# A change to a kernel

A Trainium2 kernel in raw Bass. Each change is traced through the code before it is run; then its result is given, and at the end why.

## The inputs

From the reference program:

~~~python
kernel_name = 'mk_seq_postln_d1_jaxref_r4_920df3'
_drawn_inputs = setup_inputs
def setup_inputs(seed: int=0):
    np.random.seed(seed)
    _w = jnp.asarray
    def _L0_attn_setup():
        import jax, jax.numpy as jnp
        import numpy as np
        B, T, C, H = (2, 512, 256, 16)
        HS = C // H
        def _rope_cos_sin(t, hs):
            pos = jnp.arange(t, dtype=jnp.float32)[:, None]
            i = jnp.arange(1, hs // 2 + 1, dtype=jnp.float32)[None]
            theta = 1.0 / 10000.0 ** (2.0 * (i - 1.0) / hs)
            ang = pos * theta
            return (jnp.cos(ang), jnp.sin(ang))
        def _apply_rope(u, cos, sin):
            u2 = u.reshape(*u.shape[:-1], HS // 2, 2)
            x0, x1 = (u2[..., 0], u2[..., 1])
            c = cos[None, None]
            s = sin[None, None]
            r0 = x0 * c - x1 * s
            r1 = x0 * s + x1 * c
            return jnp.stack([r0, r1], axis=-1).reshape(u.shape)
        key = jax.random.key(seed)
        ks = jax.random.split(key, 5)
        return {'x': jax.random.normal(ks[0], (B, T, C), dtype=jnp.float32), 'W_qkv': jax.random.normal(ks[1], (C, 3 * C), dtype=jnp.float32) * 0.02, 'b_qkv': jax.random.normal(ks[2], (3 * C,), dtype=jnp.float32) * 0.02, 'W_proj': jax.random.normal(ks[3], (C, C), dtype=jnp.float32) * 0.02, 'b_proj': jax.random.normal(ks[4], (C,), dtype=jnp.float32) * 0.02}
    _L0_attn_in = _L0_attn_setup()
    def _L0_ffn_setup():
        import jax, jax.numpy as jnp
        import numpy as np
        B, S, D = (4, 512, 256)
        E = 8
        DFF = 1024
        CAP_FACTOR = 1.25
        key = jax.random.key(seed)
        ks = jax.random.split(key, 4)
        std_gate = float(np.sqrt(0.1 / D))
        inputs = jax.random.normal(ks[0], (B, S, D), dtype=jnp.float32)
        gate_w = jax.random.normal(ks[1], (E, D), dtype=jnp.float32) * std_gate
        w1 = jax.random.normal(ks[2], (E, D, DFF), dtype=jnp.float32) * (1.0 / np.sqrt(D))
        b1 = jnp.zeros((E, DFF), dtype=jnp.float32)
        w2 = jax.random.normal(ks[3], (E, DFF, D), dtype=jnp.float32) * (1.0 / np.sqrt(DFF))
        b2 = jnp.zeros((E, D), dtype=jnp.float32)
        return {'inputs': inputs, 'gate_w': gate_w, 'w1': w1, 'b1': b1, 'w2': w2, 'b2': b2}
    _L0_ffn_in = _L0_ffn_setup()
    _d = {'L0_attn_x': _L0_attn_in['x'], 'L0_attn_W_qkv': _L0_attn_in['W_qkv'], 'L0_attn_b_qkv': _L0_attn_in['b_qkv'], 'L0_attn_W_proj': _L0_attn_in['W_proj'], 'L0_attn_b_proj': _L0_attn_in['b_proj'], 'L0_ffn_gate_w': _L0_ffn_in['gate_w'], 'L0_ffn_w1': _L0_ffn_in['w1'], 'L0_ffn_b1': _L0_ffn_in['b1'], 'L0_ffn_w2': _L0_ffn_in['w2'], 'L0_ffn_b2': _L0_ffn_in['b2']}
    _x0 = _d['L0_attn_x']
    _d['L0_attn_x'] = jax.random.normal(jax.random.fold_in(jax.random.key(seed), 1), (2, 2048, 256), dtype=_x0.dtype)
    del _x0
    return _d
def setup_inputs(seed=0):
    import zlib
    import numpy as np
    out = dict(_drawn_inputs(seed))
    spreads = {'L0_ffn_b1': (0.0, 0.569), 'L0_ffn_b2': (0.0, 0.406)}
    factors = {'L0_attn_W_qkv': 6.14, 'L0_attn_b_qkv': 4.281, 'L0_attn_W_proj': 3.342}
    for name, (base, spread) in spreads.items():
        noise = np.random.default_rng([zlib.crc32(name.encode()), seed]).standard_normal(out[name].shape)
        drawn = base * np.exp(spread * noise) if base else spread * noise
        out[name] = jnp.asarray(drawn.astype(out[name].dtype))
    for name, factor in factors.items():
        out[name] = (out[name] * factor).astype(out[name].dtype)
    return out
~~~

## The kernel

This version passes the check below. Parts that the changes do not touch are left out, as marked.

~~~python
import math
from contextlib import ExitStack
import numpy as np
import concourse.bass as bass
from concourse import mybir
F32 = mybir.dt.float32
BF16 = mybir.dt.bfloat16
F32R = mybir.dt.float32r
U32 = mybir.dt.uint32
ALU = mybir.AluOpType
ACT = mybir.ActivationFunctionType
AX = mybir.AxisListType
P = 128
B, T, C, H = 2, 2048, 256, 16
HS = C // H
KT = C // P
E, DFF = 8, 1024
CAP = math.ceil(1.25 * B * T / E)
CHUNK = 512
NCH = T // CHUNK
TPC = CHUNK // P
QKG = 2 * C // P
SCALE = 1.0 / math.sqrt(HS)
EPS = 1e-5
TERMS = [(0, 0), (0, 1), (1, 0), (1, 1), (0, 2), (2, 0)]
NTERM = len(TERMS)
SROWS = NTERM * HS
NPIECE = 3
KROWS = SROWS + NPIECE
HPU = 4
NG = H // HPU
UNITS = B * NG
VW = 2 * HS
LOWEST = -3.0e38
def in_register(engine, value):
    return value if isinstance(value, int) else engine.to_reg(value)
def project_qkv(nc, x, wqk, wv, bqk, bv2, rope_cos, rope_sin, ident, no_rows, pieces_d, v_d, slots_d):
    with ExitStack() as ctx:
        def sb(name, shape, dt=F32):
            return ctx.enter_context(nc.sbuf_tensor(name, shape, dt))
        def ps(name, shape, dt=F32):
            return ctx.enter_context(nc.psum_tensor(name, shape, dt))
        def sem(name):
            return ctx.enter_context(nc.semaphore(name))
# ... lines 45 to 90 left out
        def _(sp):
            for semaphore in primed:
                sp.sem_inc(semaphore, 1)
            def load_x(b, c):
                k = 2 * b + c // 2
                sp.wait_ge(x_turned[c % 2], 1 + k)
                sp.dma_start(xin[c % 2][:], x[b, c]).then_inc(x_loaded[c % 2], 16)
            def store(b, c):
                done = (NCH * b + c + 1)
                cols = slice(c * CHUNK, (c + 1) * CHUNK)
                sp.wait_ge(v_ready, 1 + 2 * done)
                sp.dma_start(v_d[b, c], vt[c % 2][:].rearrange("p t h w -> p t (h w)")).then_inc(v_stored[c % 2], 16)
                for n, (ready, piece) in enumerate(((hi_ready, hi), (mid_ready, mid), (low_ready, low))):
                    sp.wait_ge(ready, QKG * done)
                    sp.dma_start(pieces_d[b, n, :, :, cols], piece[c % 2][:]).then_inc(pieces_stored[c % 2], 16)
            sp.dma_start(id_s[:], ident).then_inc(id_loaded, 16)
            sp.dma_start(xin[0][:], x[0, 0]).then_inc(x_loaded[0], 16)
            sp.dma_start(wqk_s[:], wqk).then_inc(wqk_loaded, 16)
            sp.dma_start(bqk_s[:], bqk).then_inc(wqk_loaded, 16)
            for part, cols in enumerate((slice(0, CHUNK), slice(CHUNK, T))):
                sp.dma_start(cos_s[:, cols], rope_cos[:, cols]).then_inc(rope_loaded[part], 16)
                sp.dma_start(sin_s[:, cols], rope_sin[:, cols]).then_inc(rope_loaded[part], 16)
                if part == 0:
                    sp.dma_start(wv_s[:], wv).then_inc(wv_loaded, 16)
                    sp.dma_start(bv_s[:], bv2).then_inc(wv_loaded, 16)
                    sp.dma_start(xin[1][:], x[0, 1]).then_inc(x_loaded[1], 16)
            with sp.Fori(0, B - 1) as b:
                for c in range(NCH):
                    if c + 2 < NCH:
                        load_x(b, c + 2)
                    else:
                        load_x(b + 1, c + 2 - NCH)
                    store(b, c)
            sp.dma_start(slots_d, no_rows).then_inc(slots_filled, 16)
            for c in range(NCH):
                if c + 2 < NCH:
                    load_x(B - 1, c + 2)
                store(B - 1, c)
            sp.wait_ge(slots_filled, 16)
            for i in range(2):
                sp.wait_ge(pieces_stored[i], 1 + 16 * NPIECE * B * NCH // 2)
                sp.wait_ge(v_stored[i], 1 + 16 * B * NCH // 2)
        @block.tensor
        def _(pe):
            pe.wait_ge(id_loaded, 16)
            def turn(b, c):
                i, n = c % 2, NCH * b + c
                pe.wait_ge(x_loaded[i], 16 * (2 * b + c // 2 + 1))
                pe.wait_ge(xT_ready, 1 + KT * n)
                for kt in range(KT):
                    for t in range(TPC):
                        last = nc.tensor.transpose(psT[:, kt, t * P:(t + 1) * P],
                                                   xin[i][:, t, kt * P:(kt + 1) * P], id_s[:])
                last.then_inc(x_turned[i], 1)
            def project_qk(b, c):
                i, n = c % 2, NCH * b + c
                pe.wait_ge(xT_ready, 1 + KT * (n + 1))
                pe.wait_ge(raw_ready, 1 + QKG * n)
                for g in range(QKG):
                    for kt in range(KT):
                        last = nc.tensor.matmul(psP[:, g, :], wqk_s[:, kt, g * P:(g + 1) * P], xT[i][:, kt, :],
                                                start=(kt == 0), stop=(kt == KT - 1))
                    last.then_inc(qk_projected, 1)
            def project_v(b, c):
                i, n = c % 2, NCH * b + c
                pe.wait_ge(v_ready, 1 + 2 * n)
                for t in range(TPC):
                    for kt in range(KT):
                        last = nc.tensor.matmul(psV[:, t, :], xT[i][:, kt, t * P:(t + 1) * P], wv_s[:, kt, :],
                                                start=(kt == 0), stop=(kt == KT - 1))
                    if t % 2:
                        last.then_inc(v_projected, 1)
            def batch(b, last_one):
                for c in range(NCH):
                    project_qk(b, c)
                    if c + 1 < NCH:
                        turn(b, c + 1)
                    elif not last_one:
                        turn(b + 1, 0)
                    project_v(b, c)
            turn(0, 0)
            pe.wait_ge(wqk_loaded, 32)
            pe.wait_ge(wv_loaded, 32)
            with pe.Fori(0, B - 1) as b:
                batch(b, False)
            batch(B - 1, True)
        @block.scalar
        def _(act):
            def turn(b, c):
                i = c % 2
                act.wait_ge(x_turned[i], 1 + 2 * b + c // 2 + 1)
                for kt in range(KT):
                    nc.scalar.activation(xT[i][:, kt, :], psT[:, kt, :], ACT.Copy).then_inc(xT_ready, 1)
            def evacuate(b, c, g):
                i, n = c % 2, NCH * b + c
                act.wait_ge(qk_projected, QKG * n + g + 1)
                nc.scalar.activation(raw[i][:, g, :], psP[:, g, :], ACT.Identity,
                                     bias=bqk_s[:, g:g + 1]).then_inc(raw_ready, 1)
            def cut_hi(b, c, g):
                i, n = c % 2, NCH * b + c
                if g == 0:
                    act.wait_ge(pieces_stored[i], 1 + 16 * NPIECE * (2 * b + c // 2))
                act.wait_ge(roped, QKG * n + g + 1)
                nc.scalar.activation(hi[i][:, g, :], raw[i][:, g, :], ACT.Copy).then_inc(hi_ready, 1)
            def cut_mid(b, c, g):
                i, n = c % 2, NCH * b + c
                act.wait_ge(rest_ready, QKG * n + g + 1)
                nc.scalar.activation(mid[i][:, g, :], rots[i][:, g, :], ACT.Copy).then_inc(mid_ready, 1)
            def batch(b, last_one):
                for c in range(NCH):
                    evacuate(b, c, 0)
                    for g in range(QKG):
                        if g + 1 < QKG:
                            evacuate(b, c, g + 1)
                        elif c + 1 < NCH:
                            turn(b, c + 1)
                        elif not last_one:
                            turn(b + 1, 0)
                        cut_hi(b, c, g)
                        if g:
                            cut_mid(b, c, g - 1)
                    cut_mid(b, c, QKG - 1)
            turn(0, 0)
            act.wait_ge(wqk_loaded, 32)
            with act.Fori(0, B - 1) as b:
                batch(b, False)
            batch(B - 1, True)
        @block.vector
        def _(dve):
            for i in range(2):
                nc.vector.memset(vt[i][:], 1.0).then_inc(ones_set, 1)
            dve.wait_ge(ones_set, 2)
            dve.wait_ge(wv_loaded, 32)
            swap = [r ^ 1 for r in range(32)]
            def rope(b, c, g):
                i, n, cols = c % 2, NCH * b + c, slice(c * CHUNK, (c + 1) * CHUNK)
                done = QKG * n + g + 1
                raws = in_register(dve, 1 + done)
                dve.wait_ge(rope_loaded[min(c, 1)], 32)
                dve.wait_ge(raw_ready, raws)
                nc.vector.stream_shuffle(rot[i][:, g, :], raw[i][:, g, :], mask=swap).then_inc(rotated, 1)
                if g:
                    rest(b, c, g - 1)
                dve.wait_ge(rotated, done)
                nc.vector.tensor_tensor(rots[i][:, g, :], rot[i][:, g, :], sin_s[:, cols],
                                        ALU.mult).then_inc(rot_scaled, 1)
                dve.wait_ge(cos_scaled, done)
                dve.wait_ge(rot_scaled, done)
                nc.vector.tensor_tensor(raw[i][:, g, :], xcos[i][:, g, :], rots[i][:, g, :],
                                        ALU.add).then_inc(roped, 1)
            def rest(b, c, g):
                i, done = c % 2, QKG * (NCH * b + c) + g + 1
                dve.wait_ge(hi_ready, done)
                dve.wait_ge(roped, done)
                nc.vector.tensor_tensor(rots[i][:, g, :], raw[i][:, g, :], hi[i][:, g, :],
                                        ALU.subtract).then_inc(rest_ready, 1)
            with dve.Fori(0, B) as b:
                for c in range(NCH):
                    for g in range(QKG):
                        rope(b, c, g)
                    dve.wait_ge(v_stored[c % 2], 1 + 16 * (2 * b + c // 2))
                    for half in range(2):
                        dve.wait_ge(v_projected, 2 * (NCH * b + c) + half + 1)
                        tiles = slice(2 * half, 2 * half + 2)
                        nc.vector.tensor_tensor(vt[c % 2][:, tiles, :, 0:HS],
                                                psV[:, tiles, :].rearrange("p t (h d) -> p t h d", d=HS),
                                                bv_s[:].rearrange("p t (h d) -> p t h d", d=HS),
                                                ALU.add).then_inc(v_ready, 1)
                        if half == 0:
                            rest(b, c, QKG - 1)
        @block.gpsimd
        def _(pool):
            def scale_cos(b, c, g):
                i, n, cols = c % 2, NCH * b + c, slice(c * CHUNK, (c + 1) * CHUNK)
                done = in_register(pool, 1 + QKG * n + g + 1)
                pool.wait_ge(rope_loaded[min(c, 1)], 32)
                pool.wait_ge(raw_ready, done)
                nc.gpsimd.tensor_tensor(xcos[i][:, g, :], raw[i][:, g, :], cos_s[:, cols],
                                        ALU.mult).then_inc(cos_scaled, 1)
            def cut_low(b, c, g):
                i, n = c % 2, NCH * b + c
                pool.wait_ge(mid_ready, QKG * n + g + 1)
                nc.gpsimd.tensor_tensor(low[i][:, g, :], rots[i][:, g, :], mid[i][:, g, :],
                                        ALU.subtract).then_inc(low_ready, 1)
            with pool.Fori(0, B) as b:
                for c in range(NCH):
                    pool.wait_ge(pieces_stored[c % 2], 1 + 16 * NPIECE * (2 * b + c // 2))
                    for g in range(QKG):
                        scale_cos(b, c, g)
                        if g >= 2:
                            cut_low(b, c, g - 2)
                    for g in range(QKG - 2, QKG):
                        cut_low(b, c, g)
ORDER = range(NCH - 1, -1, -1)
STEPS = [(c, kb, max(0, kb * P - c * CHUNK)) for c in ORDER for kb in range(TPC * (c + 1))]
NSTEP = len(STEPS)
LAST = [max(n for n, s in enumerate(STEPS) if s[0] == c) for c in range(NCH)]
DIAG = [n for n, (c, kb, _) in enumerate(STEPS) if kb >= TPC * c]
NQT = T // P
MAXJOBS = [(i, t, j, min(CHUNK, (i + 1) * P - t * CHUNK), t == i // TPC)
           for t in ORDER for i in range(TPC * t, NQT) for j in range(HPU)]
NMAX = len(MAXJOBS)
TURNED = (slice(0, 2), slice(2, 4))
NRING = NMAX + 2
assert NRING % 3 == 0 and NSTEP % 2 == 0
EARLY, FIRST_MAX, END_MAX, TURN_AT = 20, 1, 33, 35
EARLY_EACH = 4
# ... lines 298 to 310 left out
PLAN = max_plan()
EARLY_PLAN = {n: range(min(EARLY, EARLY_EACH * k), min(EARLY, EARLY_EACH * (k + 1)))
              for k, n in enumerate(range(TURN_AT, NSTEP))}
EARLY_REST = range(min(EARLY, EARLY_EACH * (NSTEP - TURN_AT)), EARLY)
def attention(nc, pieces_d, v_d, causal, ident16, o_d):
    with ExitStack() as ctx:
        def sb(name, shape, dt=F32):
            return ctx.enter_context(nc.sbuf_tensor(name, shape, dt))
        def sem(name):
            return ctx.enter_context(nc.semaphore(name))
# ... lines 321 to 333 left out
        scores = [ctx.enter_context(nc.psum_tensor(f"scores{p}", [P, 2, CHUNK], F32)) for p in range(2)]
        ring = [ctx.enter_context(nc.psum_tensor(f"ring{i}", [P, CHUNK], F32)) for i in range(3)]
        out_p = ctx.enter_context(nc.psum_tensor("out_p", [P, CHUNK], F32))
# ... lines 337 to 352 left out
        N_FOLD = 4
# ... lines 354 to 356 left out
        def _(sp):
            for semaphore in primed:
                sp.sem_inc(semaphore, 1)
            def load_chunk(b, g, i, c):
                cols = slice(c * CHUNK, (c + 1) * CHUNK)
                for r, (qp, kp) in enumerate(TERMS):
                    rows = slice(r * HS, (r + 1) * HS)
                    for stack, side, piece in ((q_stack, 0, qp), (k_stack, 1, kp)):
                        sp.dma_start(stack[i][rows, :, cols],
                                     pieces_d[b, piece, side, g, :, :, cols]).then_inc(stack_loaded[i][c], 16)
            def load_v(b, g, i):
                sp.dma_start(v_s[i][:], v_d[b, :, :, :, g]).then_inc(v_loaded[i], 16)
            def load_max(i):
                for pc in range(NPIECE):
                    at = (pc % 2) * HPU * NQT
                    sp.dma_start(q_stack[i][SROWS + pc:SROWS + pc + 1],
                                 max_rows[at:at + HPU * NQT, pc // 2, :]).then_inc(max_loaded[i], 16)
            def store_o(u, b, g, c):
                copied = in_register(sp, 1 + NCH * u + NCH - c)
                sp.wait_ge(const_loaded, 32)
                sp.wait_ge(o_copied, copied)
                sp.dma_start(o_d[NCH * b + c, g], o_s[c % 2][:]).then_inc(o_stored[c % 2], 16)
# ... lines 379 to 409 left out
        def _(pe):
# ... lines 411 to 436 left out
            def max_job(u, i, m):
                qt, t, j, w, _ = MAXJOBS[m]
                if not (isinstance(u, int) and u == 0 and m < 3):
                    pe.wait_ge(ring_read, NRING * u + m - 2)
                nc.tensor.matmul(ring[m % 3][:, 0:w], q_stack[i][0:SROWS, j, qt * P:(qt + 1) * P],
                                 k_stack[i][0:SROWS, j, t * CHUNK:t * CHUNK + w],
                                 start=True, stop=True).then_inc(ring_full, 1)
            def wait_chunk(i, m, uses):
                qt, t, j, _, _ = MAXJOBS[m]
                if (qt, j) == (TPC * t, 0):
                    pe.wait_ge(stack_loaded[i][t], 16 * 2 * NTERM * uses)
# ... lines 448 to 455 left out
            def maxima(u, i, uses, jobs):
                for m in jobs:
                    wait_chunk(i, m, uses)
                    max_job(u, i, m)
# ... lines 460 to 492 left out
        def _(act):
            def exp_step(u, n):
                off = STEPS[n][2]
                for p in range(2):
                    act.wait_ge(scores_ready[p], NSTEP * u + n + 1)
                    if p == 0:
                        act.wait_ge(pv_done[n % 2], 1 + (NSTEP // 2) * u + n // 2)
                    nc.scalar.activation(probs[n % 2][:, 2 * p:2 * p + 2, off:CHUNK], scores[p][:, :, off:CHUNK],
                                         ACT.Exp, scale=SCALE).then_inc(exp_done[p], 1)
            def copy_o(u, c):
                n = LAST[c]
                act.wait_ge(pv_done[n % 2], 1 + (NSTEP // 2) * u + n // 2 + 1)
                act.wait_ge(o_stored[c % 2], 1 + 16 * (2 * u + (NCH - 1 - c) // 2))
                nc.scalar.activation(o_s[c % 2][:], out_p[:], ACT.Copy).then_inc(o_copied, 1)
            def unit(u, ahead):
                for n in range(1, NSTEP):
                    exp_step(u, n)
                    for c in ORDER:
                        if n - 1 == LAST[c]:
                            copy_o(u, c)
                if ahead:
                    exp_step(u + 1, 0)
                copy_o(u, 0)
            exp_step(0, 0)
            with act.Fori(0, UNITS - 1) as u:
                unit(u, True)
            unit(UNITS - 1, False)
        @block.vector
        def _(dve):
            nc.vector.memset(part_max[:], LOWEST).then_inc(maxima_set, 1)
            nc.vector.memset(max_pieces[:], 0.0).then_inc(maxima_set, 1)
            dve.wait_ge(maxima_set, 2)
            dve.wait_ge(const_loaded, 32)
            def read_max(u, m):
                qt, t, j, w, diag = MAXJOBS[m]
                out = part_max[:, qt, j, t:t + 1]
                if diag:
                    full = in_register(dve, NRING * u + m + 1)
                    read = in_register(dve, NRING * u + m - 3)
                    dve.wait_ge(const_loaded, 32)
                    dve.wait_ge(ring_full, full)
                    if not (isinstance(u, int) and u == 0 and m < 4):
                        dve.wait_ge(ring_read, read)
                    nc.vector.tensor_tensor_reduce(out=scratch[:, j, 0:w], in0=ring[m % 3][:, 0:w],
                                                   in1=mask_s[:, CHUNK - w:CHUNK], scale=1.0, scalar=LOWEST,
                                                   op0=ALU.add, op1=ALU.max, accum_out=out).then_inc(ring_read, 1)
                else:
                    dve.wait_ge(ring_full, NRING * u + m + 1)
                    nc.vector.tensor_reduce(out, ring[m % 3][:, 0:w], axis=AX.X, op=ALU.max).then_inc(ring_read, 1)
            def fold_maxima(u):
                dve.wait_ge(ring_read, NRING * u + NMAX)
                nc.vector.tensor_reduce(row_max[:].rearrange("p j i -> p i j"), part_max[:], axis=AX.X,
                                        op=ALU.max).then_inc(fold, 1)
                dve.wait_ge(fold, N_FOLD * u + 1)
                nc.vector.tensor_scalar(max_pieces[:, 0], row_max[:], -1.0, None, ALU.mult).then_inc(fold, 1)
                dve.wait_ge(fold, N_FOLD * u + 2)
                nc.vector.scalar_tensor_tensor(max_rest[:], row_max[:], -1.0, max_pieces[:, 0],
                                               ALU.mult, ALU.subtract).then_inc(fold, 1)
                dve.wait_ge(fold, N_FOLD * u + 3)
                nc.vector.tensor_copy(max_pieces[:, 1], max_rest[:]).then_inc(fold, 1)
                dve.wait_ge(fold, N_FOLD * u + 4)
                nc.vector.tensor_tensor(max_pieces[:, 2], max_rest[:], max_pieces[:, 1],
                                        ALU.subtract).then_inc(pieces_ready, 1)
                for s in range(2):
                    m = NMAX + s
                    dve.wait_ge(ring_full, NRING * u + m + 1)
                    nc.vector.tensor_copy(max_rows[:, s, :],
                                          ring[m % 3][:, 0:P // 2].bitcast(BF16)).then_inc(ring_read, 1)
            for m in range(NMAX):
                read_max(0, m)
            fold_maxima(0)
            with dve.Fori(1, UNITS) as u:
                for m in range(NMAX):
                    read_max(u, m)
                fold_maxima(u)
        @block.gpsimd
        def _(pool):
            for i in range(2):
                nc.gpsimd.memset(k_stack[i][SROWS:KROWS], 1.0).then_inc(ones_set, 1)
            with pool.Fori(0, UNITS) as u:
                for d, n in enumerate(DIAG):
                    off = STEPS[n][2]
                    done = in_register(pool, NSTEP * u + n + 1)
                    pool.wait_ge(const_loaded, 32)
                    for p in range(2):
                        pool.wait_ge(exp_done[p], done)
                    block_ = probs[n % 2][:, :, off:off + P]
                    nc.gpsimd.affine_select(out=block_, in_=block_, compare_op=ALU.is_ge, fill=0.0, base=0,
                                            pattern=[[0, HPU], [1, P]], channel_multiplier=-1).then_inc(masked, 1)
RW = C + 4
PROB, TOKEN = C, C + 1
NOWHERE = 1.0e6
TILES = B * T // P
NBLK = CAP // P
FT = DFF // P
assert CAP == NBLK * P
def project_and_gate(nc, x, o_d, wproj, bproj, gate, ident, before, ones, prefer, slot_base, tok0, slots_d, out_d,
                     w_whole, w_first):
    with ExitStack() as ctx:
        def sb(name, shape, dt=F32):
            return ctx.enter_context(nc.sbuf_tensor(name, shape, dt))
        def ps(name, shape, dt=F32):
            return ctx.enter_context(nc.psum_tensor(name, shape, dt))
        def sem(name):
            return ctx.enter_context(nc.semaphore(name))
# ... lines 598 to 684 left out
        N_GATE = 15
# ... lines 686 to 688 left out
        def _(sp):
            for semaphore in primed:
                sp.sem_inc(semaphore, 1)
            def load(n, i):
                sp.dma_start(o_s[i][:], o_d[n]).then_inc(loaded[i], 16)
                sp.dma_start(x_s[i][:], x[n]).then_inc(loaded[i], 16)
            def load_two_ahead(n, i):
                turned, summed = in_register(sp, TPC * (n + 1)), in_register(sp, n + 1)
                sp.wait_ge(w_loaded, 16 * (n_w - 1))
                sp.wait_ge(o_turned, turned)
                sp.wait_ge(xb_ready, summed)
                load(n + 2, i)
            def store(n, i):
                done = in_register(sp, 1 + TPC * (n + 1))
                sp.wait_ge(w_loaded, 16 * (n_w - 1))
                sp.wait_ge(plain_ready, done)
                sp.dma_start(out_d[n], plain[i][:]).then_inc(plain_stored[i], 16)
            load(0, 0)
            for dst, src in ((id_s, ident), (bproj_s, bproj), (wproj_s, wproj), (gate_s, gate), (before_s, before),
                             (ones_s, ones), (prefer_s, prefer), (slot_base_s, slot_base), (token_s, tok0)):
                sp.dma_start(dst[:], src).then_inc(w_loaded, 16)
            load(1, 1)
            load_two_ahead(0, 0)
            with sp.Fori(0, NC3 // 2 - 2) as k:
                for i in (1, 0):
                    n = 2 * k + 2 - i
                    load_two_ahead(n, i)
                    store(n - 1, 1 - i)
            load_two_ahead(NC3 - 3, 1)
            for dst, src in zip(w_whole, w_first):
                sp.dma_start(dst[:], src).then_inc(w_first_loaded, 16)
            for n in range(NC3 - 4, NC3):
                store(n, n % 2)
            for i in range(2):
                sp.wait_ge(plain_stored[i], 1 + 16 * NC3 // 2)
            sp.wait_ge(w_first_loaded, 32)
# ... lines 725 to 753 left out
            def turn_x1(n, i):
                pe.wait_ge(rows_ready, TPC * (n + 1))
                for kt in range(KT):
                    for t in range(TPC):
                        last = nc.tensor.transpose(psD[:, kt, t * P:(t + 1) * P],
                                                   rows[i][:, t, kt * P:(kt + 1) * P], id_s[:])
                last.then_inc(x1_turned, 1)
# ... lines 761 to 814 left out
        def _(act):
            act.wait_ge(w_loaded, 16 * (n_w - 1))
            act.wait_ge(set_up, 2)
            def copy_yT(n, t):
                act.wait_ge(y_turned, TPC * n + t + 1)
                nc.scalar.activation(yT[t % 2][:], psB[:], ACT.Copy).then_inc(yT_ready, 1)
            def deviations(n, i):
                act.wait_ge(mv_ready, TPC * (n + 1))
                nc.scalar.activation(std[i][:], mv[i][:, :, 1], ACT.Sqrt, bias=eps_s[:]).then_inc(std_ready, 1)
                act.wait_ge(var_step, 2 * (n + 1))
                nc.scalar.activation(std2[i][:], var2[i][:], ACT.Sqrt, bias=eps_s[:]).then_inc(std2_ready, 1)
            def copy_x1T(n):
                act.wait_ge(x1_turned, n + 1)
                for kt in range(KT):
                    nc.scalar.activation(x1T[:, kt, :], psD[:, kt, :], ACT.Copy).then_inc(x1T_ready, 1)
            def exponentials(n):
                act.wait_ge(shifted_ready, n + 1)
                nc.scalar.activation(expd[:], shifted[:], ACT.Exp).then_inc(exp_ready, 1)
            def plain_rows(n, i, h, tiles):
                if tiles[0] == 0:
                    act.wait_ge(rstd2_ready, n + 1)
                    act.wait_ge(plain_stored[i], 1 + 16 * h)
                for t in tiles:
                    nc.scalar.activation(plain[i][:, t, :], rows[i][:, t, 0:C], ACT.Copy,
                                         scale=rstd2[i][:, t:t + 1]).then_inc(plain_ready, 1)
            def both(n, i, h_before):
                copy_yT(n, 0)
                plain_rows(n - 1, 1 - i, h_before, (0, 1))
                copy_yT(n, 1)
                plain_rows(n - 1, 1 - i, h_before, (2, 3))
                copy_yT(n, 2)
                copy_x1T(n - 1)
                copy_yT(n, 3)
                exponentials(n - 1)
                deviations(n, i)
            for t in range(TPC):
                copy_yT(0, t)
            deviations(0, 0)
            with act.Fori(0, NC3 // 2 - 1) as k:
                both(2 * k + 1, 1, k)
                both(2 * k + 2, 0, k)
            both(NC3 - 1, 1, NC3 // 2 - 1)
            copy_x1T(NC3 - 1)
            plain_rows(NC3 - 1, 1, NC3 // 2 - 1, range(TPC))
            exponentials(NC3 - 1)
        @block.vector
        def _(dve):
# ... lines 862 to 876 left out
            def residual(n, i, t):
# ... lines 878 to 886 left out
                dve.wait_ge(set_up, 4)
                dve.wait_ge(stat_ready, done)
                nc.vector.bn_aggr(mv[i][:, t, :], stats[t % 2][:]).then_inc(mv_ready, 1)
            def norm_chunk(n, i, h):
# ... lines 891 to 900 left out
                for t in range(TPC):
                    nc.vector.tensor_scalar(rows[i][:, t, 0:C], res[i][:, t, :], mv[i][:, t, 0:1],
                                            rstd[i][:, t:t + 1], ALU.subtract, ALU.mult).then_inc(rows_ready, 1)
            def norm_plain(n, i):
                dve.wait_ge(std2_ready, n + 1)
                nc.vector.reciprocal(rstd2[i][:], std2[i][:]).then_inc(rstd2_ready, 1)
            def step(n, k, instruction):
                instruction.then_inc(gate_step, 1)
            def wait_step(n, k):
                dve.wait_ge(gate_step, N_GATE * n + k)
            def per_tile(ap):
                return ap.unsqueeze(2).to_broadcast([P, TPC, E])
            def choose(n):
                dve.wait_ge(logits_ready, n + 1)
                step(n, 1, nc.vector.tensor_reduce(top[:], logits, axis=AX.X, op=ALU.max))
                wait_step(n, 1)
                nc.vector.tensor_tensor(shifted[:], logits, per_tile(top[:]), ALU.subtract).then_inc(shifted_ready, 1)
                dve.wait_ge(shifted_ready, n + 1)
                step(n, 2, nc.vector.scalar_tensor_tensor(wanted[:], shifted[:], 0.0, prefer_s[:],
# ... lines 920 to 924 left out
            def place(n, i):
# ... lines 926 to 947 left out
                nc.vector.tensor_tensor(slot[i][:], slot1[:], dropped[:], ALU.add).then_inc(slots_ready, 1)
            def both(n, i, h, last=False):
                norm_plain(n - 1, 1 - i)
                normalise(n, 2)
# ... lines 952 to 978 left out
        @block.gpsimd
        def _(pool):
            for i in range(2):
                nc.gpsimd.dma_start(primer[i:i + 1, :], ident[i:i + 1, :]).then_inc(rows_sent[i], 16)
            pool.wait_ge(w_loaded, 16 * (n_w - 1))
            def add_bias(n, i, h):
                pool.wait_ge(loaded[i], 32 * (h + 1))
                if not (isinstance(n, int) and n == 0):
                    pool.wait_ge(res_ready, 1 + TPC * (n - 1))
                nc.gpsimd.tensor_tensor(xb[i][:], x_s[i][:], bproj_s[:].unsqueeze(1).to_broadcast([P, TPC, C]),
                                        ALU.add).then_inc(xb_ready, 1)
            def send(n, i):
                done = in_register(pool, 1 + (n + 1))
                pool.wait_ge(w_loaded, 16 * (n_w - 1))
                pool.wait_ge(slots_ready, done)
                for t in range(TPC):
                    nc.gpsimd.indirect_dma_start(
                        slots_d, bass.IndirectOffsetOnAxis(ap=slot[i][:, t:t + 1], axis=0),
                        rows[i][:, t, :], None, bounds_check=E * CAP - 1, oob_is_err=False,
                    ).then_inc(rows_sent[i], 16)
            add_bias(0, 0, 0)
            add_bias(1, 1, 0)
            with pool.Fori(0, NC3 // 2 - 1) as k:
                add_bias(2 * k + 2, 0, k + 1)
                send(2 * k, 0)
                add_bias(2 * k + 3, 1, k + 1)
                send(2 * k + 1, 1)
            for n in (NC3 - 2, NC3 - 1):
                send(n, n % 2)
            for i in range(2):
                pool.wait_ge(rows_sent[i], 16 + 16 * TPC * NC3 // 2)
def experts(nc, slots_d, w_whole, w1, b1, w2, b2, ident, out_d):
    with ExitStack() as ctx:
        def sb(name, shape, dt=F32):
            return ctx.enter_context(nc.sbuf_tensor(name, shape, dt))
        def ps(name, shape, dt=F32):
            return ctx.enter_context(nc.psum_tensor(name, shape, dt))
        def sem(name):
            return ctx.enter_context(nc.semaphore(name))
# ... lines 1018 to 1020 left out
        w_hi = [[sb(f"w1_hi{i}", [P, KT, DFF], F32R), sb(f"w2_hi{i}", [P, FT, C], F32R)] for i in range(2)]
        w_lo = [[sb(f"w1_lo{i}", [P, KT, DFF], F32R), sb(f"w2_lo{i}", [P, FT, C], F32R)] for i in range(2)]
        b1_s = [sb(f"b1_s{i}", [P, FT]) for i in range(2)]
        b2_s = [sb(f"b2_s{i}", [P, C]) for i in range(2)]
        xe = [sb(f"xe{i}", [P, NBLK, RW]) for i in range(2)]
        token = [sb(f"token{i}", [P, NBLK], U32) for i in range(2)]
        x_hi = [sb(f"x_hi{i}", [P, NBLK * KT, P], F32R) for i in range(2)]
        x_lo = [sb(f"x_lo{i}", [P, NBLK * KT, P], F32R) for i in range(2)]
        h_whole = [sb(f"h_whole{i}", [P, CAP]) for i in range(2)]
        h_hi = sb("h_hi", [P, FT, CAP], F32R)
        h_lo = sb("h_lo", [P, FT, CAP], F32R)
        eo = [sb(f"eo{i}", [P, C]) for i in range(2)]
        z = [sb(f"z{i}", [P, C]) for i in range(2)]
        stats = [sb(f"p4_stats{i}", [P, 6]) for i in range(2)]
        mv = [sb(f"p4_mv{i}", [P, 2]) for i in range(2)]
        std = [sb(f"p4_std{i}", [P, 1]) for i in range(2)]
        rstd = [sb(f"p4_rstd{i}", [P, 1]) for i in range(2)]
        fin = [sb(f"fin{i}", [P, NBLK, C]) for i in range(2)]
        psX = [ps(f"psX{i}", [P, CHUNK]) for i in range(2)]
        psH = [ps(f"psH{i}", [P, CHUNK]) for i in range(4)]
        psY = [ps(f"psY{i}", [P, CHUNK]) for i in range(2)]
        PARTS = [(0, 3), (3, NBLK)]
        PAIRS = [(blk, kt) for blk in range(NBLK) for kt in range(KT)]
        TURNS = [PAIRS[k:k + 4] for k in range(0, len(PAIRS), 4)]
        NT = len(TURNS)
        ALL_TURNS = range(NT)
        TURNS_AT = {2: (0, 1), 3: (2,)}
        TURNS_AFTER = {0: (0, 1), 2: (2,)}
        CUTS = [(0, slice(0, 1)), (0, slice(1, KT)), (1, slice(0, FT // 2)), (1, slice(FT // 2, FT))]
        NCUT = len(CUTS)
        const_loaded = sem("p4_const")
        eps_set = sem("p4_eps_set")
        w_loaded = sem("p4_w")
        w_hi_ready = sem("w_hi_ready")
        w_lo_ready = sem("w_lo_ready")
        xe_loaded = [sem(f"p4_xe{i}") for i in range(2)]
        turned = sem("turned")
        x_hi_ready = sem("x_hi_ready")
        x_lo_ready = sem("x_lo_ready")
        up_done = sem("up_done")
        relu_done = sem("relu_done")
        h_hi_ready = sem("h_hi_ready")
        h_lo_ready = sem("h_lo_ready")
        y_done = sem("y_done")
        eo_ready = sem("eo_ready")
        z_ready = sem("z_ready")
        stat_ready = sem("p4_stat")
        mv_ready = sem("p4_mvr")
        std_ready = sem("p4_stdr")
        rstd_ready = sem("p4_rstdr")
        fin_ready = sem("fin_ready")
        token_ready = sem("token_ready")
        sent = [sem(f"sent{i}") for i in range(2)]
        block = ctx.enter_context(nc.Block())
        @block.sync
        def _(sp):
            def load_weights(e):
                for dst, src in zip(w_whole, (w1, w2)):
                    sp.dma_start(dst[:], src[e]).then_inc(w_loaded, 16)
            def load_rows(e, i):
                for dst, src in ((xe, slots_d), (b1_s, b1), (b2_s, b2)):
                    sp.dma_start(dst[i][:], src[e]).then_inc(xe_loaded[i], 16)
            sp.dma_start(id_s[:], ident).then_inc(const_loaded, 16)
            load_rows(0, 0)
            load_rows(1, 1)
            sp.wait_ge(w_lo_ready, NCUT)
            load_weights(1)
            with sp.Fori(0, E // 2 - 1) as k:
                for i in range(2):
                    e = 2 * k + i
                    cut = in_register(sp, NCUT * (e + 2))
                    used = in_register(sp, NBLK * (e + 1))
                    sp.wait_ge(const_loaded, 16)
                    sp.wait_ge(z_ready, used)
                    load_rows(e + 2, i)
                    sp.wait_ge(const_loaded, 16)
                    sp.wait_ge(w_lo_ready, cut)
                    load_weights(e + 2)
        @block.tensor
        def _(pe):
# ... lines 1101 to 1111 left out
            def up(e, i):
                pe.wait_ge(w_lo_ready, NCUT * e + NCUT // 2)
                pe.wait_ge(x_lo_ready, NT * (e + 1))
                for ft in range(FT):
                    cols = slice(ft * P, (ft + 1) * P)
                    if not (isinstance(e, int) and e == 0 and ft < 2):
                        pe.wait_ge(relu_done, 2 * FT * e + 2 * (ft - 1))
                    for part, (b0, b1_) in enumerate(PARTS):
                        out = psH[2 * (ft % 2) + part][:, 0:(b1_ - b0) * P]
# ... lines 1121 to 1128 left out
            def down(e, i, uses_next):
                pe.wait_ge(w_lo_ready, NCUT * (e + 1))
                for blk in range(NBLK):
                    n, slots = NBLK * e + blk, slice(blk * P, (blk + 1) * P)
# ... lines 1133 to 1137 left out
                    for ft in range(FT):
                        if blk == 0:
                            pe.wait_ge(h_lo_ready, FT * e + ft + 1)
                        nc.tensor.matmul(out, h_hi[:, ft, slots], w_hi[i][1][:, ft, :], start=(ft == 0), stop=False)
                        nc.tensor.matmul(out, h_hi[:, ft, slots], w_lo[i][1][:, ft, :], start=False, stop=False)
# ... lines 1143 to 1157 left out
        def _(act):
            def take_turn(e, i, groups):
                for s in groups:
                    group = TURNS[s]
                    act.wait_ge(turned, NT * e + s + 1)
                    nc.scalar.activation(x_hi[i][:, 4 * s:4 * s + len(group), :].rearrange("p a q -> p (a q)"),
                                         psX[s % 2][:, 0:len(group) * P], ACT.Copy).then_inc(x_hi_ready, 1)
            def relu(e, i):
                for ft in range(FT):
                    for part, (b0, b1_) in enumerate(PARTS):
                        act.wait_ge(up_done, 2 * (FT * e + ft) + part + 1)
                        if part == 0 and not (isinstance(e, int) and e == 0 and ft < 2):
                            act.wait_ge(h_lo_ready, FT * e + ft - 1)
                        nc.scalar.activation(h_whole[ft % 2][:, b0 * P:b1_ * P],
                                             psH[2 * (ft % 2) + part][:, 0:(b1_ - b0) * P],
                                             ACT.Relu, bias=b1_s[i][:, ft:ft + 1]).then_inc(relu_done, 1)
            def cut_weights(e, i, piece):
                if piece == 0 and not (isinstance(e, int) and e == 0):
                    act.wait_ge(w_loaded, 32 * e)
                m, part = CUTS[piece]
                nc.scalar.activation(w_hi[i][m][:, part, :], w_whole[m][:, part, :],
                                     ACT.Copy).then_inc(w_hi_ready, 1)
            def deviation(e, blk):
                act.wait_ge(mv_ready, NBLK * e + blk + 1)
                nc.scalar.activation(std[blk % 2][:], mv[blk % 2][:, 1:2], ACT.Sqrt,
                                     bias=eps_s[:]).then_inc(std_ready, 1)
            def expert(e, i):
                relu(e, i)
                for blk in range(NBLK):
                    if blk < NCUT:
                        cut_weights(e + 1, 1 - i, blk)
                    deviation(e, blk)
                    take_turn(e + 1, 1 - i, TURNS_AFTER.get(blk, ()))
            act.wait_ge(eps_set, 1)
            for piece in range(NCUT):
                cut_weights(0, 0, piece)
            take_turn(0, 0, ALL_TURNS)
            expert(0, 0)
            with act.Fori(0, E // 2 - 1) as k:
                for i in range(2):
                    expert(2 * k + 1 + i, 1 - i)
            relu(E - 1, 1)
            for blk in range(NBLK):
                deviation(E - 1, blk)
        @block.vector
        def _(dve):
            nc.vector.memset(eps_s[:], EPS).then_inc(eps_set, 1)
            def cut_rows(e, i, groups):
                for s in groups:
                    group = TURNS[s]
                    dve.wait_ge(x_hi_ready, NT * e + s + 1)
                    hi, lo = (x[i][:, 4 * s:4 * s + len(group), :].rearrange("p a q -> p (a q)") for x in (x_hi, x_lo))
                    nc.vector.tensor_tensor(lo, psX[s % 2][:, 0:len(group) * P], hi, ALU.subtract).then_inc(x_lo_ready, 1)
            def cut_hidden(e):
                for ft in range(FT):
                    dve.wait_ge(relu_done, 2 * (FT * e + ft + 1))
                    nc.vector.tensor_copy(h_hi[:, ft, :], h_whole[ft % 2][:]).then_inc(h_hi_ready, 1)
                    dve.wait_ge(h_hi_ready, FT * e + ft + 1)
                    nc.vector.tensor_tensor(h_lo[:, ft, :], h_whole[ft % 2][:], h_hi[:, ft, :],
                                            ALU.subtract).then_inc(h_lo_ready, 1)
            def combine(e, i, blk):
                n, h = NBLK * e + blk, blk % 2
                dve.wait_ge(y_done, n + 1)
                nc.vector.tensor_tensor(eo[h][:], psY[h][:, 0:C], b2_s[i][:], ALU.add).then_inc(eo_ready, 1)
                dve.wait_ge(eo_ready, n + 1)
                nc.vector.scalar_tensor_tensor(z[h][:], eo[h][:], xe[i][:, blk, PROB:PROB + 1],
                                               xe[i][:, blk, 0:C], ALU.mult, ALU.add).then_inc(z_ready, 1)
                dve.wait_ge(z_ready, n + 1)
                nc.vector.bn_stats(stats[h][:], z[h][:]).then_inc(stat_ready, 1)
                done = in_register(dve, n + 1)
                dve.wait_ge(eps_set, 1)
                dve.wait_ge(stat_ready, done)
                nc.vector.bn_aggr(mv[h][:], stats[h][:]).then_inc(mv_ready, 1)
            def norm(e, i, blk):
                n, h = NBLK * e + blk, blk % 2
                dve.wait_ge(std_ready, n + 1)
                nc.vector.reciprocal(rstd[h][:], std[h][:]).then_inc(rstd_ready, 1)
                dve.wait_ge(rstd_ready, n + 1)
                nc.vector.tensor_scalar(fin[i][:, blk, :], z[h][:], mv[h][:, 0:1], rstd[h][:, 0:1],
                                        ALU.subtract, ALU.mult).then_inc(fin_ready, 1)
            def finish(e, i, uses, last=False):
                dve.wait_ge(xe_loaded[i], 48 * uses)
                dve.wait_ge(sent[i], 16 + 16 * NBLK * (uses - 1))
                nc.vector.tensor_copy(token[i][:], xe[i][:, :, TOKEN]).then_inc(token_ready, 1)
                for blk in range(NBLK):
                    combine(e, i, blk)
                    if blk:
                        norm(e, i, blk - 1)
                    if blk and not last:
                        cut_rows(e + 1, 1 - i, TURNS_AFTER.get(blk - 1, ()))
                norm(e, i, NBLK - 1)
            for piece, (m, part) in enumerate(CUTS):
                dve.wait_ge(w_hi_ready, piece + 1)
                nc.vector.tensor_tensor(w_lo[0][m][:, part, :], w_whole[m][:, part, :], w_hi[0][m][:, part, :],
                                        ALU.subtract).then_inc(w_lo_ready, 1)
            cut_rows(0, 0, ALL_TURNS)
            with dve.Fori(0, E // 2 - 1) as k:
                for i in range(2):
                    e = 2 * k + i
                    cut_hidden(e)
                    finish(e, i, k + 1)
            cut_hidden(E - 2)
            finish(E - 2, 0, E // 2)
            cut_hidden(E - 1)
            finish(E - 1, 1, E // 2, last=True)
        @block.gpsimd
        def _(pool):
            for i in range(2):
                nc.gpsimd.dma_start(primer[i:i + 1, :], ident[i:i + 1, :]).then_inc(sent[i], 16)
            def cut_weights(e, i, piece):
                pool.wait_ge(w_hi_ready, NCUT * e + piece + 1)
                m, part = CUTS[piece]
                nc.gpsimd.tensor_tensor(w_lo[i][m][:, part, :], w_whole[m][:, part, :], w_hi[i][m][:, part, :],
                                        ALU.subtract).then_inc(w_lo_ready, 1)
            def expert(e, i, last):
                for blk in range(NBLK):
                    if blk < NCUT and not last:
                        cut_weights(e + 1, 1 - i, blk)
                    done = in_register(pool, NBLK * e + blk + 1)
                    pool.wait_ge(eps_set, 1)
                    if blk == 0:
                        pool.wait_ge(token_ready, e + 1)
                    pool.wait_ge(fin_ready, done)
                    nc.gpsimd.indirect_dma_start(
                        out_d, bass.IndirectOffsetOnAxis(ap=token[i][:, blk:blk + 1], axis=0),
                        fin[i][:, blk, :], None, bounds_check=B * T - 1, oob_is_err=False,
                    ).then_inc(sent[i], 16)
            with pool.Fori(0, E // 2 - 1) as k:
                for i in range(2):
                    expert(2 * k + i, i, False)
            expert(E - 2, 0, False)
            expert(E - 1, 1, True)
            for i in range(2):
                pool.wait_ge(sent[i], 16 + 16 * NBLK * (E // 2))
def constants():
    bf = mybir.dt.np(BF16)
    row = np.arange(P)
    pos = np.arange(T, dtype=np.float32)[None]
    theta = (1.0 / np.float32(10000.0) ** (2.0 * (row % HS // 2).astype(np.float32) / HS)).astype(np.float32)
    angle = pos * theta[:, None]
    sign = np.where(row % 2 == 0, -1.0, 1.0).astype(np.float32)[:, None]
    causal = np.zeros((P, CHUNK), np.float32)
    causal[:, CHUNK - P:] = np.where(row[:, None] >= row[None], 0.0, LOWEST)
    no_row = np.zeros((P, RW), np.float32)
    no_row[:, TOKEN] = NOWHERE
    eye = np.eye(P, dtype=np.float32)
    return {
        "rope_cos": np.cos(angle).astype(np.float32),
        "rope_sin": (np.sin(angle) * sign).astype(np.float32),
        "causal": causal,
        "no_row": no_row,
        "ident": eye,
        "ident16": eye.astype(bf),
        "before": (row[:, None] < row[None]).astype(bf),
        "ones16": np.ones((P, P), bf),
        "prefer": np.broadcast_to((E - np.arange(E)).astype(np.float32), (P, TPC, E)).copy(),
        "slot_base": np.broadcast_to((CAP * np.arange(E)).astype(np.float32), (P, TPC, E)).copy(),
        "tok0": (row[:, None] + P * np.arange(TPC)[None]).astype(np.float32),
    }
def program(nc, a, out, scratch):
# ... lines 1318 to 1328 left out
    with (nc.sbuf_tensor("w1_whole", [P, KT, DFF], F32) as w1_whole,
          nc.sbuf_tensor("w2_whole", [P, FT, C], F32) as w2_whole):
        w_whole = (w1_whole, w2_whole)
# ... lines 1332 to 1338 left out
def kernel(L0_attn_x, L0_attn_W_qkv, L0_attn_b_qkv, L0_attn_W_proj, L0_attn_b_proj, L0_ffn_gate_w,
# ... lines 1340 to 1361 left out
    a = {k: nc.dram_tensor(k, v.shape, mybir.dt.from_np(v.dtype), kind="ExternalInput").ap() for k, v in arrays.items()}
    out = nc.dram_tensor("out", [B, T, C], F32, kind="ExternalOutput").ap()
    scratch = [nc.dram_tensor(n, s, dt, kind="Internal").ap() for n, s, dt in (
# ... lines 1365 to 1369 left out
~~~

## The check

Each version is built for the chip and then run in the instruction-level simulator with its race detector on. The run must end, and the outputs must be finite and agree with the reference within bounds. A version can fail by a data race, a semaphore race, a deadlock, NaN or inf, wrong values, a read of memory that it has not written, or a refusal by the build. The simulator fills memory that was never written with NaN and refuses most reads of bytes that still belong to an earlier tile. The race detector takes semaphore waits and drains, with what follows from them, as order. Queue order serves between TensorE's matmuls and transposes, except in the row-tile case below; on another engine it does not order a compute instruction's write after an earlier compute instruction's read, whatever the distance. It also counts as data races, when nothing orders them, two engines on one PSUM bank and 32-partition quadrant, reads included; two matmuls from different row tiles of one tiling mode into one bank and quadrant; and two Pool instructions in which different Q7 cores both read or both write the same 16 partitions, the cores being counted from each operand's start partition. A wait on an engine's compute instruction covers its earlier compute instructions. Most reads of SBUF or PSUM bytes last written under another tensor's name are refused, padding included.

## Change 1, to the kernel above

~~~diff
--- before.py
+++ after.py
@@ -1048,6 +1048,8 @@
         TURNS_AFTER = {0: (0, 1), 2: (2,)}
         CUTS = [(0, slice(0, 1)), (0, slice(1, KT)), (1, slice(0, FT // 2)), (1, slice(FT // 2, FT))]
         NCUT = len(CUTS)
+        UP_CUTS = {1: 0, 2: 1}
+        DOWN_CUTS = {2: 2, 5: 3}
         const_loaded = sem("p4_const")
         eps_set = sem("p4_eps_set")
         w_loaded = sem("p4_w")
@@ -1208,8 +1210,15 @@
                     dve.wait_ge(x_hi_ready, NT * e + s + 1)
                     hi, lo = (x[i][:, 4 * s:4 * s + len(group), :].rearrange("p a q -> p (a q)") for x in (x_hi, x_lo))
                     nc.vector.tensor_tensor(lo, psX[s % 2][:, 0:len(group) * P], hi, ALU.subtract).then_inc(x_lo_ready, 1)
-            def cut_hidden(e):
+            def cut_weights(e, i, piece):
+                m, part = CUTS[piece]
+                dve.wait_ge(w_hi_ready, NCUT * e + piece + 1)
+                nc.vector.tensor_tensor(w_lo[i][m][:, part, :], w_whole[m][:, part, :], w_hi[i][m][:, part, :],
+                                        ALU.subtract).then_inc(w_lo_ready, 1)
+            def cut_hidden(e, i):
                 for ft in range(FT):
+                    if ft in DOWN_CUTS and not (isinstance(e, int) and e == 0):
+                        cut_weights(e, i, DOWN_CUTS[ft])
                     dve.wait_ge(relu_done, 2 * (FT * e + ft + 1))
                     nc.vector.tensor_copy(h_hi[:, ft, :], h_whole[ft % 2][:]).then_inc(h_hi_ready, 1)
                     dve.wait_ge(h_hi_ready, FT * e + ft + 1)
@@ -1245,38 +1254,35 @@
                         norm(e, i, blk - 1)
                     if blk and not last:
                         cut_rows(e + 1, 1 - i, TURNS_AFTER.get(blk - 1, ()))
+                    if blk in UP_CUTS and not last:
+                        cut_weights(e + 1, 1 - i, UP_CUTS[blk])
                 norm(e, i, NBLK - 1)
-            for piece, (m, part) in enumerate(CUTS):
-                dve.wait_ge(w_hi_ready, piece + 1)
-                nc.vector.tensor_tensor(w_lo[0][m][:, part, :], w_whole[m][:, part, :], w_hi[0][m][:, part, :],
-                                        ALU.subtract).then_inc(w_lo_ready, 1)
+            for piece in range(NCUT):
+                cut_weights(0, 0, piece)
             cut_rows(0, 0, ALL_TURNS)
             with dve.Fori(0, E // 2 - 1) as k:
                 for i in range(2):
                     e = 2 * k + i
-                    cut_hidden(e)
+                    cut_hidden(e, i)
                     finish(e, i, k + 1)
-            cut_hidden(E - 2)
+            cut_hidden(E - 2, 0)
             finish(E - 2, 0, E // 2)
-            cut_hidden(E - 1)
+            cut_hidden(E - 1, 1)
             finish(E - 1, 1, E // 2, last=True)
         @block.gpsimd
         def _(pool):
             for i in range(2):
                 nc.gpsimd.dma_start(primer[i:i + 1, :], ident[i:i + 1, :]).then_inc(sent[i], 16)
-            def cut_weights(e, i, piece):
-                pool.wait_ge(w_hi_ready, NCUT * e + piece + 1)
-                m, part = CUTS[piece]
-                nc.gpsimd.tensor_tensor(w_lo[i][m][:, part, :], w_whole[m][:, part, :], w_hi[i][m][:, part, :],
-                                        ALU.subtract).then_inc(w_lo_ready, 1)
-            def expert(e, i, last):
+            def expert(e, i):
                 for blk in range(NBLK):
-                    if blk < NCUT and not last:
-                        cut_weights(e + 1, 1 - i, blk)
-                    done = in_register(pool, NBLK * e + blk + 1)
-                    pool.wait_ge(eps_set, 1)
                     if blk == 0:
-                        pool.wait_ge(token_ready, e + 1)
+                        listed = in_register(pool, e + 1)
+                        done = in_register(pool, NBLK * e + 1)
+                        pool.wait_ge(eps_set, 1)
+                        pool.wait_ge(token_ready, listed)
+                    else:
+                        done = in_register(pool, NBLK * e + blk + 1)
+                        pool.wait_ge(eps_set, 1)
                     pool.wait_ge(fin_ready, done)
                     nc.gpsimd.indirect_dma_start(
                         out_d, bass.IndirectOffsetOnAxis(ap=token[i][:, blk:blk + 1], axis=0),
@@ -1284,9 +1290,9 @@
                     ).then_inc(sent[i], 16)
             with pool.Fori(0, E // 2 - 1) as k:
                 for i in range(2):
-                    expert(2 * k + i, i, False)
-            expert(E - 2, 0, False)
-            expert(E - 1, 1, True)
+                    expert(2 * k + i, i)
+            expert(E - 2, 0)
+            expert(E - 1, 1)
             for i in range(2):
                 pool.wait_ge(sent[i], 16 + 16 * NBLK * (E // 2))
 def constants():
~~~

### Trace

1. The diff, hunk by hunk.
   - Hunk 1 adds `UP_CUTS = {1: 0, 2: 1}` and `DOWN_CUTS = {2: 2, 5: 3}`, plain dictionaries.
   - Hunk 2 adds a DVE `cut_weights(e, i, piece)`: it waits on `w_hi_ready`, reads `w_whole[m]` and `w_hi[i][m]`, writes `w_lo[i][m]` and increments `w_lo_ready`. `cut_hidden` takes `i` and calls it at `ft` 2 and 5 under a guard.
   - Hunk 3, in `finish`: cuts 0 and 1 of expert `e + 1` at `blk` 1 and 2. The prologue becomes four `cut_weights(0, 0, piece)` calls. `cut_hidden` calls gain the index.
   - The same hunk removes `cut_weights` and `last` from Pool's `expert` and puts `token_ready` behind `in_register`.
   - Hunk 4 adjusts Pool's calls of `expert`.

2. Constants. `CAP` = ceil(1.25·4096/8) = 640, so `NBLK` = 5; `KT` = 2, `FT` = 8, `NCUT` = 4, `NT` = 3. Pieces 0 and 1 cover `w1`; piece 2 covers `w2` slices 0–3, piece 3 slices 4–7. No SBUF or PSUM is added.

3. Operand legality. The DVE `tensor_tensor` subtract over F32 and F32R SBUF tensors has the same form as the old prologue's instruction on `w_lo[0]`. Only the index changes to `i`, and `w_lo[1]` is allocated alike. Every operand starts at partition 0, so quadrants agree. Legal.

4. Prologue. Pieces 0–3 with `e` = 0 wait for `w_hi_ready` 1, 2, 3, 4 and raise `w_lo_ready` to 4. This equals the removed loop exactly.

5. Cuts in `finish(e)`, steady state. At `blk` 1 the DVE waits for `w_hi_ready >= 4(e+1)+1`. ACT's `expert(e, i)` gives that at its `blk` 0, after `relu(e, i)` and before `deviation(e, 0)`; the DVE has already passed `norm(e, i, 0)`, which needs that deviation. At `blk` 2 the DVE needs ACT's `blk` 1 cut, which precedes `deviation(e, 1)`, already consumed by `norm(e, i, 1)`. No cycle. `w_lo[1-i][0]` was last read for expert `e - 1`; the DVE reaches this point after `y_done` of expert `e`, a later TensorE matmul, so those reads are covered.

6. Could the late cuts 2 and 3 deadlock SP? For `e + 1`, SP waits `w_lo_ready >= 4(e+2)`, met by intent at `ft` 5 of `cut_hidden(e+1)`. `load_weights(e+2)` is needed by ACT only after `relu(e+1)`, and that relu waits on `h_lo_ready`, which the DVE keeps producing. ACT's cut 3 for `e + 1` comes in its `expert(e)`, before `relu(e+1)`. No circular wait.

7. Does the guard in `cut_hidden` skip expert 0? The line is `if ft in DOWN_CUTS and not (isinstance(e, int) and e == 0):`. The only caller for expert 0 is
   `with dve.Fori(0, E // 2 - 1) as k:` … `e = 2 * k + i` … `cut_hidden(e, i)`.
   `k` runs 0, 1, 2 at run time, and `e` is an expression over the loop variable. The code itself treats such a value as not an int: `in_register` returns an int unchanged and otherwise calls `engine.to_reg`. Where the int guard must fire, the first trip is peeled: ACT calls `expert(0, 0)` before its loop from `2 * k + 1 + i`, and attention's DVE runs `read_max(0, m)` before `dve.Fori(1, UNITS)`. Here the DVE loop starts at expert 0 with no peel. The guard is decided when the body is built, `isinstance(e, int)` is false, and the cut is emitted for every trip, `k = 0, i = 0` included.

8. First trip, `e` = 0, by hand. `w_lo_ready` is 4 after the prologue. `cut_hidden` passes `ft` 0 and 1. At `ft` 2 it runs `cut_weights(0, 0, 2)`: `w_hi_ready >= 3` already holds. The instruction reads `w_whole[1][:, 0:4, :]` a second time and rewrites `w_lo[0][1][:, 0:4, :]`; `w_lo_ready` becomes 5. At `ft` 5 piece 3 repeats over slices 4–7 and the count becomes 6.

9. Is that second read of `w_whole[1]` ordered against the DMA? SP runs `sp.wait_ge(w_lo_ready, NCUT)` and then `load_weights(1)`, which writes both `w_whole` tensors. The value 4 is reached in the prologue, so the DMA may start before, during or after the repeated cuts. On the DVE side the waits before `ft` 2 are `x_hi_ready`, `relu_done`, `h_hi_ready` and the met `w_hi_ready`. The chain behind `relu_done` runs through TensorE's `up` and ACT's `relu(0, 0)`; ACT's first wait on `w_loaded`, in `cut_weights(1, 1, 0)`, comes after all of `relu(0, 0)`. No printed wait puts the DMA's completion before the read. Nor does SP wait for 5 or 6 before loading. The DMA write and the DVE read of `w_whole[1]` are unordered: a data race, on bytes of the second weight DMA.

10. A second unordered pair. TensorE's `down` for expert 0 waits `w_lo_ready >= 4`, already true from the prologue. At `blk` 0, `ft` 4 it waits for `h_lo_ready` 5 and then reads `w_lo[0][1][:, 4, :]`. The DVE's repeated piece 3 writes that slice just after making `h_lo_ready` 5. Nothing orders the read with the write. (`down` is partly left out, but these waits and this matmul are printed.)

11. Later counts. After `cut_hidden(0)` the count stands at 6 instead of 4, and `finish(0)` brings it to 8. SP's `cut = NCUT * (e + 2)` = 8 is then met before pieces 2 and 3 of expert 1 are cut, so `load_weights(2)` may overwrite `w_whole` early. The same surplus of 2 persists: `down(1)` waits for 8 and can start before its own low parts exist. More races and wrong numbers follow, but no hang, since counts only run high.

12. Semaphore check. `w_lo_ready` now has one incrementing engine, the DVE, in queue order, whereas before Pool also raised it. Different increments do not compete, so this is not a semaphore race.

13. Pool after the removal. `token_ready` is still waited at `blk` 0, `fin_ready` at every block, and the `sent` counts are unchanged. The removed `w_hi_ready` wait served only the removed cuts. This part closes.

14. Weighing. The repeated cuts for expert 0 are emitted on every schedule and race with `load_weights(1)` on `w_whole[1]`, early in the experts phase. Overwritten low parts would also give wrong values, but the race detector meets the unordered pair first, and a hang has no support. The forecast is a data race.

Verdict before the run: it fails with a data race (chance of passing: 4 in 100).

### Result

The version failed with a data race.

~~~text
RaceCondition: Single-core race (core 0)
READ(w2_whole) without proper synchronization with prior op WRITE(w2_whole) that updates p4_w to 32, but this READ only waited on p4_w >= 0. The prior op is SDMA packets on HWDGE queue of SP (qSPDynamicHW) engines 0,1,2,3,4,5,6,7,8,9,10,11,12,13,14,15 (#543 on engine 0).
Prior Instruction I-9297 :  SP DMACopy out=[dt.float32@w2_whole_set:[[2048, 128], [256, 8], [1, 256]]] in=[dt.float32@w2_set+262144:[[256, 128], [32768, 8], [1, 256]]] queue=qSPDynamicHW mode=Copy oob_is_err=True cce_op=AluOpType.bypass single_packet=False ant_dge_precooked=True  update:S[p4_w]+=16
Current Instruction I-10995 : DVE TensorTensor wait:S[w_hi_ready]>=R[DVE_tmp_10992] out=[dt.float32r@w2_lo0_set:[[2048, 128], [1, 1024]]] in=[dt.float32@w2_whole_set:[[2048, 128], [1, 1024]], dt.float32r@w2_hi0_set:[[2048, 128], [1, 1024]]] op=AluOpType.subtract  update:S[w_lo_ready]++1
~~~

## Trying a fix

Steps 7 to 9 found it: the DVE `TensorTensor` reading 1024 elements of `w2_whole` into `w2_lo0` is trip 0's repeated piece 2, and the SP `DMACopy` raising `p4_w` to 32 is `load_weights(1)`. Expert 0's pieces 2 and 3 must be cut only once.

~~~diff
--- before.py
+++ after.py
@@ -1218,5 +1218,5 @@
             def cut_hidden(e, i):
                 for ft in range(FT):
-                    if ft in DOWN_CUTS and not (isinstance(e, int) and e == 0):
+                    if ft in DOWN_CUTS:
                         cut_weights(e, i, DOWN_CUTS[ft])
                     dve.wait_ge(relu_done, 2 * (FT * e + ft + 1))
@@ -1258,5 +1258,5 @@
                         cut_weights(e + 1, 1 - i, UP_CUTS[blk])
                 norm(e, i, NBLK - 1)
-            for piece in range(NCUT):
+            for piece in range(NCUT // 2):
                 cut_weights(0, 0, piece)
             cut_rows(0, 0, ALL_TURNS)
~~~

The prologue now leaves `w_lo_ready` at 2, enough for `up(0)`; `cut_hidden(0)` raises it to 4, which releases `load_weights(1)` and `down(0)`. Each expert then adds exactly 4, so later thresholds fit too. ACT needs the new weights only after `relu(0, 0)`, so no waiting cycle appears. The left-out TensorE lines, or a second race hidden so far, are the remaining risk, and it looks small. Chance of passing: 90 in 100.

The patched version passed the check.

The run confirms that cutting pieces 2 and 3 once ends the race, and the check found no second fault; the patched version was not run on a chip. It cures the fault. By reading, the prologue's shorter range does so, and dropping the guard changes no emitted instruction; neither hunk ran alone. Given up is the overlap of `load_weights(1)` with the start of `cut_hidden(0)`. By reading, peeling expert 0 off the DVE loop, with the guard and the full prologue kept, would also serve (not run).

## Why change 1 failed

A guard on `isinstance(e, int)` is settled when the body is built, so it can skip only a call that passes a plain int. Before the change Pool cut weights for `e + 1` alone, so expert 0's pieces came from the prologue only.

A chip could be harmed too (not run): the Trainium skill's DMA page counts data as landed only at the full completion count, which this read never waits for, so low parts could mix two experts' weights.

The trace in hindsight. The forecast was right, and steps 7 to 9 decided it. Step 12 ends rightly, but its reason that different increments do not compete is false as a rule: an increment that a `wait_ge` did not count can race with it unless it is ordered after the wait or after the increments that the wait counted. Here the DVE's queue order gives the second.

Step 11 leaves out that `up(1)` waits for 4 + 2 = 6, already met before expert 1's pieces 0 and 1 are cut. That is harmless, since `up(1)` also waits for `x_lo_ready` 6, which the DVE reaches at `blk` 3 of `finish(0)`, after both cuts (not run). The patched version has neither step 10's fault nor step 11's surplus: its counts go 2, 4, 6, 8.

Step 10 names printed waits, but lines of `down` are left out, so its claim that nothing orders the pair is not fully shown. The races of steps 10 and 11 were not reported.

To carry over. When work moves into a helper with an `isinstance(e, int) and e == 0` guard, check that the first trip is really called with an int. If it is not, as here, where `e` is computed from the `Fori` variable `k`, the guard skips nothing: leave those pieces out of the prologue, or peel the first trip.
